# A change to a kernel

A Trainium2 kernel in raw Bass. Each change is traced through the code before it is run; then its result is given, and at the end why.

## The inputs

From the reference program:

~~~python
kernel_name = 'mk_flamingo_gated_d2_seqx_r8_8a2b3d'
~~~

The reference program's inputs, by name, type and shape:

~~~text
x: float32 [16, 64, 256]
ctx_1024: float32 [16, 64, 128]
mask_BxS2_bf1: bool [16, 64]
g_xattn: float32 [2]
g_ffn: float32 [2]
L0_xattn_Wq: float32 [256, 256]
L0_xattn_bq: float32 [256]
L0_xattn_Wk: float32 [128, 256]
L0_xattn_bk: float32 [256]
L0_xattn_Wv: float32 [128, 256]
L0_xattn_bv: float32 [256]
L0_xattn_Wkv_dca: float32 [128, 512]
L0_xattn_bkv_dca: float32 [512]
L0_xattn_qn_w: float32 [16]
L0_xattn_qn_b: float32 [16]
L0_xattn_kn_w: float32 [16]
L0_xattn_kn_b: float32 [16]
L0_xattn_kn_dca_w: float32 [16]
L0_xattn_kn_dca_b: float32 [16]
L0_xattn_Wo: float32 [256, 256]
L0_xattn_bo: float32 [256]
L0_ffn_gate_w: float32 [16, 256]
L0_ffn_Wg: float32 [16, 256, 64]
L0_ffn_Wu: float32 [16, 256, 64]
L0_ffn_Wd: float32 [16, 64, 256]
L0_ffn_sWg: float32 [256, 64]
L0_ffn_sWu: float32 [256, 64]
L0_ffn_sWd: float32 [64, 256]
L0_ffn_shared_gate_w: float32 [256, 1]
L1_xattn_Wq: float32 [256, 2048]
L1_xattn_Wk: float32 [128, 1024]
L1_xattn_Wv: float32 [128, 1024]
L1_xattn_Wo: float32 [2048, 256]
L1_ffn_lut: float32 [16]
L1_ffn_gate_idx: int32 [688, 256]
L1_ffn_up_idx: int32 [688, 256]
L1_ffn_down_idx: int32 [256, 688]
~~~

## The kernel

This version passes the check below. Parts that the changes do not touch are left out, as marked.

~~~python
from contextlib import ExitStack
import numpy as np
import concourse.bass as bass
from concourse import mybir
ALU = mybir.AluOpType
ACT = mybir.ActivationFunctionType
F32 = mybir.dt.float32
F32R = mybir.dt.float32r
BF16 = mybir.dt.bfloat16
I32 = mybir.dt.int32
U32 = mybir.dt.uint32
U8 = mybir.dt.uint8
AX = mybir.AxisListType.X
P = 128
B, S, D = 16, 64, 256
DV = 128
GROUPS = 4
TG = B * S // GROUPS
BG = TG // S
TILES = TG // P
DC = D // P
H0, HD0 = 16, 16
# ... lines 23 to 25 left out
PAIRS0 = 4
E, F, TOPK = 16, 64, 4
EC = E * F // P
# ... lines 29 to 33 left out
INTER, LUT = 688, 16
# ... lines 35 to 38 left out
ROUNDS = (DC * IG, DC * IG, FC * DG)
RMAX = max(ROUNDS)
MASKED = 1e30
NVEC = D + D
# ... lines 43 to 48 stand in the diff
NCONST = P + 2 + E
NSEL = (EC + 1) * P
class Signal:
    def __init__(self, sem, per_group):
        self.sem, self.per_group, self.n = sem, per_group, 0
    def up(self):
        self.n += 1
        return self.sem, 1
    def at(self, g, n):
        return self.sem, g * self.per_group + n
    def last(self, g):
        return self.at(g, self.n)
def build(nc, a):
    ctx = ExitStack()
    with ctx:
        def sb(name, shape, dt=F32):
            return ctx.enter_context(nc.sbuf_tensor(name, shape, dt))[:]
        def sem(name):
            return ctx.enter_context(nc.semaphore(name))
        def signals(phase, **per_group):
            return {k: Signal(sem(f"{phase}_{k}"), n) for k, n in per_group.items()}
        ps = ctx.enter_context(nc.psum_tensor("ps", [P, 8, 512], F32))[:]
# ... lines 71 to 73 left out
        const = sb("const", [P, NCONST])
        ident, parity = const[:, 0:P], const[:, P:P + 2]
        iota = const[:, P + 2:P + 2 + E]
        gates = sb("gates", [P, 4])
        tg = sb("tg", [P, 4])
        expo = sb("expo", [P, TILES])
        lut = sb("lut", [P, LUT])
        lut_step = sb("lut_step", [P, LUT // 2])
        mask_row8 = sb("mask_row8", [1, B * S], U8)
        mask_rows = sb("mask_rows", [1, 2, TG], BF16)
        ones_row = sb("ones_row", [1, P], BF16)
        mask_n8 = sb("mask_n8", [P, GROUPS * TILES], U8)
        mask_n = sb("mask_n", [P, GROUPS * TILES])
# ... lines 87 to 91 left out
        xT_hi = sb("xT_hi", [P, DC, TG], F32R)
# ... lines 93 to 96 left out
        wS_hi = sb("wS_hi", [P, NWS], F32R)
        wS_lo = sb("wS_lo", [P, NWS], F32R)
        stage = sb("stage", [P, GCW])
# ... lines 100 to 107 left out
        workr = sb("workr", [P, 8 * TG + NSEL], F32R)
        def carver(pool):
            at = [0]
            def carve(n):
                at[0] += n
                assert at[0] <= pool.shape[1], at
                return pool[:, at[0] - n:at[0]]
            return carve
        def split_tokens(v):
            return v.rearrange("p c n -> p (c n)")
        def bc_last(v, n):
            return v.unsqueeze(2).broadcast_to([v.shape[0], v.shape[1], n])
# ... lines 120 to 127 stand in the diff
        def wB(w):
            v, n = w.rearrange("p (g n) -> p g n", g=GROUPS), DC * 4 * F
            return (v[:, :, 0:n].rearrange("p g (c n) -> p g c n", c=DC),
                    v[:, :, n:2 * n].rearrange("p g (c n) -> p g c n", c=DC),
# ... lines 132 to 138 left out
        sgu_hi, sd_hi, wr_hi = wS(wS_hi)
        sgu_lo, sd_lo, wr_lo = wS(wS_lo)
        def wF(w):
            n = DC * FC * P
            return (w[:, 0:n].rearrange("p (c n) -> p c n", c=DC), w[:, n:2 * n].rearrange("p (c n) -> p c n", c=DC),
                    w[:, 2 * n:2 * n + FC * D].rearrange("p (c n) -> p c n", c=FC))
# ... lines 145 to 160 stand in the diff
                     combT_done=1, combT_hi=1, combT_lo=1, gu_done=CH, tanh_ready=CH, h1=CH, h2=CH, bc_done=CH,
                     h3=CH, h_hi=CH, h_lo=CH, out_done=1, x_done=TILES, join_done=4, join_hi=4, join_lo=4)
        B_prep_in = sem("B_prep_in")
        C = signals("C", mask_ready=2, ctx_masked=TILES, cx_hi=1, cx_lo=1, q_done=2 * PAIRS1, q_ready=2 * PAIRS1,
                    scores_done=4, maxed=4, shifted=4, exp_ready=4, summed=4, recip_ready=4, probs_ready=4,
                    pT_done=4, pT_hi=4, pT_lo=4, z_done=2 * BG, z_hi=2 * BG, z_lo=2 * BG, out_done=2, x_done=2,
                    bits=4 * 3, level1=8 * 3, chosen=3 * 3, dec_hi=3, dec_lo=3)
        C_nat_in, C_idx_in = sem("C_nat_in"), sem("C_idx_in")
        Dp = signals("D", gu_done=FC, tanh_ready=FC, h1=FC, h3=FC, h_hi=FC, h_lo=FC, out_done=1,
                     x_done=TILES)
        def front_stats(dve, f, g):
            for t in range(TILES):
                nc.vector.bn_stats(stats[:, t, :], x[:, g * TILES + t, :]).then_inc(*front["stat"].up())
            for t in range(TILES):
                dve.wait_ge(*front["stat"].at(f, t + 1))
                dve.sem_inc(waited, 1)
                nc.vector.bn_aggr(mv[:, t, :], stats[:, t, :]).then_inc(*front["stat"].up())
            dve.wait_ge(*front["stat"].at(f, 4))
            nc.vector.tensor_scalar(ve, mv[:, :, 1], 1e-5, None, ALU.add).then_inc(*front["var_ready"].up())
        def front_norm(dve, f, g):
            dve.wait_ge(*front["rstd_ready"].at(f, 1))
            for t in range(TILES):
                nc.vector.tensor_scalar(xn[:, t, :], x[:, g * TILES + t, :], mv[:, t, 0:1], rstd[:, t:t + 1],
                                        ALU.subtract, ALU.mult).then_inc(*front["xn_ready"].up())
# ... lines 185 to 187 left out
        def front_pool(pool, f):
            pool.wait_ge(*front["var_ready"].at(f, 1))
            nc.gpsimd.tensor_tensor(rstd, ve, expo, ALU.pow).then_inc(*front["rstd_ready"].up())
# ... lines 191 to 196 left out
        def front_pe(pe, f, to):
            pe.wait_ge(*front["xn_ready"].at(f, TILES))
            turn(xn, to).then_inc(*front["xT_done"].up())
        def front_upper(act, f, to):
            act.wait_ge(*front["xT_done"].at(f, 1))
            nc.scalar.copy(split_tokens(xT_hi), ps[:, to, :]).then_inc(*front["hi_ready"].up())
        def front_lower(dve, f, to):
            dve.wait_ge(*front["hi_ready"].at(f, 1))
            nc.vector.tensor_tensor(split_tokens(xT_lo), ps[:, to, :], split_tokens(xT_hi).bitcast(F32),
                                    ALU.subtract).then_inc(*front["lo_ready"].up())
# ... lines 207 to 211 left out
        def mm3(out, l_hi, l_lo, r_hi, r_lo, start, stop, loose=False):
            for i, (l, r) in enumerate(((l_hi, r_hi), (l_hi, r_lo), (l_lo, r_hi))):
                last = nc.tensor.matmul(out, l, r, start=start and i == 0, stop=stop and i == 2)
            return last
        take = carver(workA)
        qk = take(TILES * 2 * D)
        qk4 = qk.rearrange("p (t k n) -> p t k n", t=TILES, k=2)
        heads = qk.rearrange("p (h n) -> p h n", n=HD0)
        sq = take(TILES * 2 * D)
        probs = take(TILES * 1024).rearrange("p (t k n) -> p t k n", t=TILES, n=S)
        pT = take(TILES * 1024).rearrange("p (t k n) -> p t k n", t=TILES, n=P)
        vz = take(TILES * 8 * 2 * 32).rearrange("p (t k b n) -> p t k b n", t=TILES, k=8, b=2)
        vec, veck = take(NVEC), take(NVK)
        bq, bo, bkv = vec[:, 0:D], vec[:, D:2 * D], veck
        cols = take(NCOL)
        q_scale, q_shift = take(2), take(2)
        vnext = take(TILES * D).rearrange("p (t n) -> p t n", t=TILES)
# ... lines 229 to 235 stand in the diff
        aT_hi, aT_lo = (take_r(DC * TG).rearrange("p (c n) -> p c n", c=DC) for _ in range(2))
        def ctx_rows(g, lo, hi):
            return ctx_T[:, bass.ds(g * TG, TG)].rearrange("p (b n) -> p b n", b=BG)[:, :, lo:hi]
        def pe_A_kv(pe, n):
            pe.wait_ge(*A["ctx_hi"].at(n, 2))
            pe.wait_ge(*A["ctx_lo"].at(n, 2))
            for t in range(TILES):
                m = [c.rearrange("p b n -> p (b n)")[:, t * P:(t + 1) * P] for c in ctxm]
                mm3(ps[:, 4 + t, :], m[0], m[1], wkv_hi, wkv_lo, True, False)
# ... lines 245 to 254 stand in the diff
            pe.wait_ge(*A["scaled"].at(n, 1))
            for k in range(2):
                for c in range(DC):
                    for t in range(TILES):
                        last = nc.tensor.transpose(ps[:, 4 + k, c * TG + t * P:c * TG + (t + 1) * P],
                                                   qk4[:, t, k, c * P:(c + 1) * P], ident)
                last.then_inc(*A["qT_done"].up())
        def pe_A_scores(pe, n, t):
            pe.wait_ge(*A["kT_ready"].at(n, 2 * PAIRS0))
            pe.wait_ge(*A["qx_ready"].at(n, 2))
            for c in range(DC):
                o = ps[:, 2 * t + c, :].rearrange("p (a b n) -> p a b n", a=PAIRS0, b=2)
# ... lines 267 to 269 left out
                                            kx[:, k], start=True, stop=True)
            last.then_inc(*A["scores_done"].up())
        def act_A_ctx(act, n):
# ... lines 273 to 279 stand in the diff
            nc.scalar.activation(gln, gvar, ACT.Ln).then_inc(*A["act"].up())
            act.wait_ge(*A["act"].at(n, 1))
            nc.scalar.activation(guess, gln, ACT.Exp, scale=-0.5).then_inc(*A["grp_guess"].up())
        def act_A_qk(act, n):
            act.wait_ge(*A["qT_done"].at(n, 1))
            for h in range(2):
                nc.scalar.activation(qx[:, :, h, :], ps[:, 4, :].rearrange("p (k n) -> p k n", n=S), ACT.Identity,
                                     scale=q_scale[:, h:h + 1], bias=q_shift[:, h:h + 1]
                                     ).then_inc(*A["qx_ready"].up())
        def dve_A_ctx(dve, n):
            for i, (lo, hi) in enumerate(PARTS):
                dve.wait_ge(*A["ctx_hi"].at(n, i + 1))
                nc.vector.tensor_tensor(ctxm[2 * i + 1][:, :, lo:hi], ctx_rows(n, lo, hi),
                                        ctxm[2 * i][:, :, lo:hi].bitcast(F32), ALU.subtract
                                        ).then_inc(*A["ctx_lo"].up())
        def dve_A_kv(dve, n):
            for t in range(TILES):
                dve.wait_ge(*A["kv_done"].at(n, t + 1))
                nc.vector.tensor_tensor(qk4[:, t, 1, :], ps[:, 4 + t, 0:D], bkv[:, 0:D],
                                        ALU.add).then_inc(*A["kv_ready"].up())
                nc.vector.tensor_tensor(vnext[:, t, :], ps[:, 4 + t, D:2 * D], bkv[:, D:2 * D],
# ... lines 301 to 332 stand in the diff
            for b in range(2):
                r = slice(S * b, S * b + S)
                nc.vector.tensor_copy(vz[r, :, :, b, :], vnext[r].rearrange("p t (k n) -> p t k n", n=32)
                                      ).then_inc(*A["kv_ready"].up())
        def dve_A_k(dve, n):
            dve.wait_ge(*A["qT_done"].at(n, 2))
            for p in range(PAIRS0):
                for i, (lo, hi) in enumerate(PARTS):
                    r = slice(32 * p, 32 * p + 32)
                    nc.vector.tensor_scalar(kx[r, :, p, lo:hi],
                                            ps[r, 5, :].rearrange("p (k n) -> p k n", n=S)[:, :, lo:hi],
                                            cols[r, 2 + 2 * i:3 + 2 * i], cols[r, 3 + 2 * i:4 + 2 * i],
                                            ALU.mult, ALU.add).then_inc(*A["kT_ready"].up())
# ... lines 346 to 351 left out
        def pe_A_values(pe, g, t):
            pe.wait_ge(*A["pT_ready"].at(g, t + 1))
            if t == 0:
                pe.wait_ge(*A["kv_ready"].at(g, 6))
# ... lines 356 to 371 left out
        def act_A_exp(act, g, t):
            act.wait_ge(*A["shifted"].at(g, 2 * t + 2))
            v = split_tokens(probs[:, t])
            nc.scalar.activation(v, v, ACT.Exp, scale=HD0 ** -0.5).then_inc(*A["exp_ready"].up())
        def act_A_probs(act, g, t):
            act.wait_ge(*A["pT_done"].at(g, t + 1))
            nc.scalar.copy(split_tokens(pT[:, t]), split_tokens(ps[:, 2 * t:2 * t + 2, :])
                           ).then_inc(*A["pT_ready"].up())
        def act_A_an(act, g):
            act.wait_ge(*A["pv_done"].at(g, 1))
            for b in range(2):
                for h in range(2):
                    src = ps[S * h:S * h + S, 6:8, :].rearrange("p t (k b h n) -> p (t k) b h n", b=2, h=2, n=HD0)
                    dst = an[S * b:S * b + S].rearrange("p t (k h n) -> p (t k) h n", k=8, h=2)
                    nc.scalar.copy(dst[:, :, h, :], src[:, :, b, h, :]).then_inc(*A["an_ready"].up())
        def act_A_upper(act, g):
            act.wait_ge(*A["anT_done"].at(g, 1))
            nc.scalar.copy(split_tokens(aT_hi), ps[:, 6, :]).then_inc(*A["an_hi"].up())
        def act_A_prep(act, g):
            act.wait_ge(A_prep_in, g * 16 + 16)
            nc.scalar.copy(wB_hi[:, bass.ds(g * GB, GB)], stage[:, 0:GB]).then_inc(*A["prep_hi"].up())
        def dve_A_shift(dve, g, t):
# ... lines 394 to 398 left out
            for i, (lo, hi) in enumerate(PARTS):
                dve.wait_ge(*A["maxed"].at(g, 2 * t + i + 1))
                nc.vector.tensor_tensor(probs[:, t, :, lo:hi], s[:, :, lo:hi],
                                        bc_last(mxA[:, t, 16 * i:16 * i + 16], hi - lo),
                                        ALU.subtract).then_inc(*A["shifted"].up())
        def dve_A_sum(dve, g, t):
            dve.wait_ge(*A["exp_ready"].at(g, t + 1))
            for i, (lo, hi) in enumerate(PARTS):
                nc.vector.tensor_reduce(smA[:, t, 16 * i:16 * i + 16], probs[:, t, :, lo:hi], AX,
                                        ALU.add).then_inc(*A["summed"].up())
            dve.wait_ge(*A["summed"].at(g, 2 * t + 2))
            nc.vector.reciprocal(rcA[:, t, :], smA[:, t, :]).then_inc(*A["recip_ready"].up())
        def dve_A_lower(dve, g):
            dve.wait_ge(*A["an_hi"].at(g, 1))
            nc.vector.tensor_tensor(split_tokens(aT_lo), ps[:, 6, :], split_tokens(aT_hi).bitcast(F32),
                                    ALU.subtract).then_inc(*A["an_lo"].up())
        def dve_A_add(dve, g):
            dve.wait_ge(*A["o_done"].at(g, 1))
            nc.vector.tensor_tensor(an, ps[:, 7, :].rearrange("p (t n) -> p t n", t=TILES), bc_mid(bo, TILES),
                                    ALU.add).then_inc(*A["o_biased"].up())
            dve.wait_ge(*A["o_biased"].at(g, 1))
            xg = x[:, bass.ds(g * TILES, TILES), :] if not isinstance(g, int) else x[:, g * TILES:(g + 1) * TILES, :]
            nc.vector.scalar_tensor_tensor(out=xg, in0=an, scalar=tg[:, 0:1], in1=xg, op0=ALU.mult,
                                           op1=ALU.add).then_inc(*A["x_done"].up())
        def pool_A_scale(pool, g, t):
            pool.wait_ge(*A["recip_ready"].at(g, t + 1))
            for i, (lo, hi) in enumerate(PARTS):
                v = probs[:, t, :, lo:hi]
                nc.gpsimd.tensor_tensor(v, v, bc_last(rcA[:, t, 16 * i:16 * i + 16], hi - lo),
                                        ALU.mult).then_inc(*A["probs_ready"].up())
        def pool_A_prep(pool, g):
            pool.wait_ge(*A["prep_hi"].at(g, 1))
            nc.gpsimd.tensor_tensor(wB_lo[:, bass.ds(g * GB, GB)], stage[:, 0:GB],
# ... lines 432 to 438 stand in the diff
            pe_A_turn(pe, 0)
            for t in range(TILES):
                pe_A_scores(pe, 0, t)
        def pe_A(pe, g, more):
            n = g + 1
# ... lines 444 to 456 stand in the diff
            pe_A_turn_out(pe, g)
            if more:
                pe_A_scores(pe, n, 0)
            pe_A_out(pe, g)
            if more:
                pe_A_scores(pe, n, 1)
# ... lines 463 to 472 stand in the diff
            if more:
                act_A_ctx(act, n)
# ... lines 475 to 486 stand in the diff
            act_A_an(act, g)
# ... lines 488 to 539 stand in the diff
            sp.dma_start(stage[:, 0:GB], a["wB"][bass.ds(g, 1)].rearrange("o p n -> p (o n)")).then_inc(A_prep_in, 16)
            sp.wait_ge(A_prep_in, g * 16 + 16)
            sp.sem_inc(waited, 1)
            sp.wait_ge(*A["prep_lo"].at(g, 1))
            sp.sem_inc(waited, 1)
        take = carver(work)
        lgs = take(TILES * NL).rearrange("p (t n) -> p t n", t=TILES)
        m8, ixf = (take(TILES * 8).rearrange("p (t n) -> p t n", t=TILES) for _ in range(2))
        ix = take(TILES * 8).bitcast(U32).rearrange("p (t n) -> p t n", t=TILES)
        ex, chosen, wsel = (take(TILES * E).rearrange("p (t n) -> p t n", t=TILES) for _ in range(3))
        comb = take(TILES * (E + 1)).rearrange("p (t n) -> p t n", t=TILES)
# ... lines 551 to 556 left out
        sel = take_r((EC + 1) * P)[0:E + 1].rearrange("p (k n) -> p k n", k=EC + 1)
# ... lines 558 to 574 left out
        def pe_B(pe, g):
# ... lines 576 to 595 left out
            def spread(k):
# ... lines 597 to 600 left out
                nc.tensor.matmul(o, sel[:, k, :], combT_lo, start=False, stop=True).then_inc(*Bp["bc_done"].up())
# ... lines 602 to 647 left out
            down(EC).then_inc(*Bp["out_done"].up())
            pe.wait_ge(*Bp["x_done"].at(g, TILES))
        def act_B(act, g):
# ... lines 651 to 655 left out
            def upper(k):
                act.wait_ge(*Bp["h3"].at(g, k + 1))
                n = rows_B(k)
                nc.scalar.copy(h_hi[k % 3][0:n], h3[k % 3][0:n]).then_inc(*Bp["h_hi"].up())
            def join(r):
                act.wait_ge(*Bp["join_done"].at(g, r + 1))
                w = JOIN[r][0][:, bass.ds(g * HG + 2 * (r % 2), 2), :]
                nc.scalar.copy(w, ps[:, 0, :].rearrange("p (h n) -> p h n", h=2)).then_inc(*Bp["join_hi"].up())
# ... lines 664 to 666 left out
            nc.scalar.activation(sgate, lgs[:, :, E], ACT.Tanh, scale=0.5).then_inc(*Bp["gate_ready"].up())
# ... lines 668 to 671 left out
            nc.scalar.copy(combT_hi, combT).then_inc(*Bp["combT_hi"].up())
# ... lines 673 to 682 left out
        def dve_B(dve, g):
            front_stats(dve, 5 + g, after(g))
            def gated(k):
                n = rows_B(k)
                dve.wait_ge(*Bp["tanh_ready"].at(g, k + 1))
                nc.vector.scalar_tensor_tensor(out=h1[k % 3][0:n], in0=th[k % 3][0:n], scalar=1.0,
                                               in1=gate_of(k)[0:n], op0=ALU.add,
                                               op1=ALU.mult).then_inc(*Bp["h1"].up())
                dve.wait_ge(*Bp["h1"].at(g, k + 1))
                nc.vector.tensor_tensor(h2[k % 3][0:n], h1[k % 3][0:n], up_B(k), ALU.mult).then_inc(*Bp["h2"].up())
            def weighted(k):
# ... lines 694 to 696 left out
                nc.vector.tensor_tensor(h3[k % 3][0:n], h2[k % 3][0:n], spread_of(k)[0:n],
                                        ALU.mult).then_inc(*Bp["h3"].up())
            def join(r):
                dve.wait_ge(*Bp["join_hi"].at(g, r + 1))
                hi, lo = (w[:, bass.ds(g * HG + 2 * (r % 2), 2), :] for w in JOIN[r])
                nc.vector.tensor_tensor(lo, ps[:, 0, :].rearrange("p (h n) -> p h n", h=2),
                                        hi.bitcast(F32), ALU.subtract).then_inc(*Bp["join_lo"].up())
# ... lines 704 to 708 left out
            for t in range(TILES):
                nc.vector.max(m8[:, t, :], lgs[:, t, 0:E]).then_inc(*Bp["dve"].up())
            dve.wait_ge(*Bp["dve"].last(g))
            nc.vector.tensor_tensor(ex, lgs[:, :, 0:E], m8[:, :, 0:1].broadcast_to([P, TILES, E]),
                                    ALU.subtract).then_inc(*Bp["shifted"].up())
            for t in range(TILES):
                nc.vector.max_index(ix[:, t, :], m8[:, t, :], lgs[:, t, 0:E]).then_inc(*Bp["dve"].up())
# ... lines 716 to 722 left out
            nc.vector.tensor_reduce(chosen, eq, AX, ALU.add).then_inc(*Bp["dve"].up())
            dve.wait_ge(*Bp["dve"].last(g))
            dve.wait_ge(*Bp["exp_ready"].at(g, 1))
            nc.vector.tensor_tensor(wsel, ex, chosen, ALU.mult).then_inc(*Bp["dve"].up())
            dve.wait_ge(*Bp["dve"].last(g))
            nc.vector.tensor_reduce(wsum, wsel, AX, ALU.add).then_inc(*Bp["dve"].up())
# ... lines 729 to 731 left out
            nc.vector.tensor_scalar(whalf, wrec, 0.5, None, ALU.mult).then_inc(*Bp["dve"].up())
            dve.wait_ge(*Bp["dve"].last(g))
            nc.vector.tensor_tensor(comb[:, :, 0:E], wsel, bc_last(whalf, E), ALU.mult).then_inc(*Bp["comb_ready"].up())
            dve.wait_ge(*Bp["gate_ready"].at(g, 1))
            nc.vector.tensor_scalar(comb[:, :, E], sgate, 0.25, 0.25, ALU.mult, ALU.add).then_inc(*Bp["comb_ready"].up())
# ... lines 737 to 740 left out
            nc.vector.tensor_tensor(combT_lo, combT, combT_hi.bitcast(F32),
                                    ALU.subtract).then_inc(*Bp["combT_lo"].up())
# ... lines 743 to 753 left out
            dve.wait_ge(*Bp["out_done"].at(g, 1))
# ... lines 755 to 773 left out
        take = carver(work)
# ... lines 775 to 932 left out
        def dve_C(dve, g):
# ... lines 934 to 942 left out
            def shift(u):
                for s in range(2):
# ... lines 945 to 947 left out
                    nc.vector.tensor_reduce(mxC[:, n, :], sc, AX, ALU.max).then_inc(*C["maxed"].up())
# ... lines 949 to 951 left out
                    nc.vector.tensor_tensor(pC[:, s], sc, bc_last(mxC[:, n, :], S),
                                            ALU.subtract).then_inc(*C["shifted"].up())
            def sums(u):
                for s in range(2):
                    n = 2 * u + s
                    dve.wait_ge(*C["exp_ready"].at(g, n + 1))
                    nc.vector.tensor_reduce(smC[:, n, :], pC[:, s], AX, ALU.add).then_inc(*C["summed"].up())
                    dve.wait_ge(*C["summed"].at(g, n + 1))
                    nc.vector.reciprocal(rcC[:, n, :], smC[:, n, :]).then_inc(*C["recip_ready"].up())
            def lower_probs(u):
                for s in range(2):
# ... lines 963 to 965 left out
                    nc.vector.tensor_tensor(lo, ps[:, TURNED[s], :].rearrange("p (j t n) -> p j t n", j=2, t=2),
                                            hi.bitcast(F32), ALU.subtract).then_inc(*C["pT_lo"].up())
            def lower_z(u):
                for k in range(BG):
                    dve.wait_ge(*C["z_hi"].at(g, u * BG + k + 1))
                    nc.vector.tensor_tensor(z_lo[:, :, k * S:(k + 1) * S],
                                            z_of(u * BG + k).rearrange("p (h n) -> p h n", h=HALF),
                                            z_hi[:, :, k * S:(k + 1) * S].bitcast(F32),
                                            ALU.subtract).then_inc(*C["z_lo"].up())
            def add(u):
                dve.wait_ge(*C["out_done"].at(g, u + 1))
# ... lines 977 to 979 left out
                nc.vector.scalar_tensor_tensor(out=xg, in0=ps[:, 2, :].rearrange("p (t n) -> p t n", t=TILES),
                                               scalar=tg[:, 2:3], in1=xg, op0=ALU.mult,
                                               op1=ALU.add).then_inc(*C["x_done"].up())
# ... lines 983 to 1007 left out
            nc.vector.tensor_tensor(split_tokens(cx_lo), split_tokens(ctx_n), split_tokens(cx_hi).bitcast(F32),
                                    ALU.subtract).then_inc(*C["cx_lo"].up())
# ... lines 1010 to 1026 left out
        def pool_C(pool, g):
            front_pool(pool, 9 + g)
            def scale(u):
                for s in range(2):
                    n = 2 * u + s
                    pool.wait_ge(*C["recip_ready"].at(g, n + 1))
                    nc.gpsimd.tensor_tensor(pC[:, s], pC[:, s], bc_last(rcC[:, n, :], S),
                                            ALU.mult).then_inc(*C["probs_ready"].up())
            def level1(r):
# ... lines 1036 to 1040 left out
                for j in range(POOL_LEVEL1):
                    nc.gpsimd.tensor_scalar(lev[:, j, 0:n], bits[:, 0, 0:n], lut_step[:, j:j + 1],
                                            lut[:, 2 * j:2 * j + 1], ALU.mult, ALU.add).then_inc(*C["level1"].up())
            def lower(r):
                pool.wait_ge(*C["dec_hi"].at(g, r + 1))
                nc.gpsimd.tensor_tensor(decoded((fg_lo, fu_lo, fd_lo), g, r), shape_r(lev[:, 0, 0:ROUNDS[r]], r),
                                        decoded((fg_hi, fu_hi, fd_hi), g, r).bitcast(F32),
                                        ALU.subtract).then_inc(*C["dec_lo"].up())
# ... lines 1049 to 1069 left out
        take = carver(work)
# ... lines 1071 to 1075 left out
        def pe_D(pe, g, more):
# ... lines 1077 to 1102 left out
            down(FC - 1).then_inc(*Dp["out_done"].up())
            pe.wait_ge(*Dp["x_done"].at(g, TILES))
        def act_D(act, g, more):
# ... lines 1106 to 1110 left out
            def upper(k):
                n = rows_D(k)
                act.wait_ge(*Dp["h3"].at(g, k + 1))
                nc.scalar.copy(fh_hi[k % 3][0:n], fh3[k % 3][0:n]).then_inc(*Dp["h_hi"].up())
# ... lines 1115 to 1122 left out
        def dve_D(dve, g, more):
            if more:
                front_dve(dve, 13 + g, g + 1)
            for k in range(FC):
                n = rows_D(k)
                dve.wait_ge(*Dp["tanh_ready"].at(g, k + 1))
                nc.vector.scalar_tensor_tensor(out=fh1[k % 3][0:n], in0=fth[k % 3][0:n], scalar=1.0,
                                               in1=gate_of(k)[0:n], op0=ALU.add,
                                               op1=ALU.mult).then_inc(*Dp["h1"].up())
                dve.wait_ge(*Dp["h1"].at(g, k + 1))
                nc.vector.scalar_tensor_tensor(out=fh3[k % 3][0:n], in0=fh1[k % 3][0:n], scalar=0.5,
                                               in1=up_of(k)[0:n], op0=ALU.mult,
                                               op1=ALU.mult).then_inc(*Dp["h3"].up())
            if more:
                front_lower(dve, 13 + g, 0)
            dve.wait_ge(*Dp["out_done"].at(g, 1))
            for t in range(TILES):
                xt = x[:, g * TILES + t, :]
                nc.vector.scalar_tensor_tensor(out=xt, in0=ps[:, 6 + t, 0:D], scalar=tg[:, 3:4], in1=xt,
                                               op0=ALU.mult, op1=ALU.add).then_inc(*Dp["x_done"].up())
            dve.wait_ge(*Dp["x_done"].at(g, TILES))
        def pool_D(pool, g, more):
            if more:
                front_pool(pool, 13 + g)
            for k in range(FC):
                n = rows_D(k)
                pool.wait_ge(*Dp["h_hi"].at(g, k + 1))
                nc.gpsimd.tensor_tensor(fh_lo[k % 3][0:n], fh3[k % 3][0:n], fh_hi[k % 3][0:n].bitcast(F32),
                                        ALU.subtract).then_inc(*Dp["h_lo"].up())
            pool.wait_ge(*Dp["x_done"].at(g, TILES))
        def sp_D(sp, g):
            sp.wait_ge(*Dp["x_done"].at(g, TILES))
            sp.dma_start(a["out"][bass.ds(g * TILES, TILES)].rearrange("t p n -> p t n"),
                         x[:, bass.ds(g * TILES, TILES), :]).then_inc(out_done, 16)
# ... lines 1157 to 1182 stand in the diff
                sp_C(sp, g)
            with sp.Fori(0, GROUPS) as g:
                sp_D(sp, g)
            sp.wait_ge(out_done, 16 * GROUPS)
# ... lines 1187 to 1199 stand in the diff
                pe_C(pe, g)
            pe.wait_ge(*C["dec_lo"].last(GROUPS - 1))
            with pe.Fori(0, GROUPS - 1) as g:
                pe_D(pe, g, True)
# ... lines 1204 to 1227 stand in the diff
                act_D(act, g, True)
# ... lines 1229 to 1252 stand in the diff
            dve_A(dve, GROUPS - 1, False)
            dve.wait_ge(const_in, 16)
            with dve.Fori(0, GROUPS) as g:
                dve_B(dve, g)
            pad = [w[:, :, INTER:FC * P].bitcast(F32) for w in (fg_hi, fg_lo, fu_hi, fu_lo)]
            for w in pad:
                nc.vector.memset(w, 0.0).then_inc(setup_dve, 1)
# ... lines 1260 to 1264 left out
        @block.gpsimd
        def _(pool):
            nc.gpsimd.memset(expo, -0.5).then_inc(setup_pool, 1)
# ... lines 1268 to 1280 stand in the diff
                pool_D(pool, g, True)
            pool_D(pool, GROUPS - 1, False)
        for name, phase, times in (("A", A, 2), ("B", Bp, 1), ("C", C, 1), ("D", Dp, 2)):
            for key, s in phase.items():
                assert s.n == times * s.per_group, (name, key, s.n, s.per_group)
def laid_out(i):
    f = {}
    f["x"] = i["x"].reshape(GROUPS * TILES, P, D)
    c = i["ctx_1024"].reshape(B * S, DV)
    f["ctx_T"] = c.T
    f["ctx_n"] = c.reshape(GROUPS * TILES, P, DV)
    def chunks(w):
        return w.reshape(-1, P, w.shape[1]).transpose(1, 0, 2).reshape(P, -1)
# ... lines 1294 to 1300 stand in the diff
    f["cols"] = np.stack([np.tile(i[f"L0_xattn_{n}"], P // HD0)
                          for n in ("qn_w", "qn_b", "kn_w", "kn_b", "kn_dca_w", "kn_dca_b")], axis=1)
    f["gates"] = np.stack([i["g_xattn"], i["g_ffn"]], axis=1).reshape(-1)
    parts = []
    for w in (i["L0_ffn_Wg"], i["L0_ffn_Wu"]):
        parts.append(w.reshape(GROUPS, 4, DC, P, F).transpose(0, 3, 2, 1, 4).reshape(GROUPS, P, -1))
    parts.append(i["L0_ffn_Wd"].reshape(GROUPS, 2, P, D).transpose(0, 2, 1, 3).reshape(GROUPS, P, -1))
    f["wB"] = np.concatenate(parts, axis=2)
    sgu = chunks(np.concatenate([i["L0_ffn_sWg"], i["L0_ffn_sWu"]], axis=1))
    sd = np.concatenate([i["L0_ffn_sWd"], np.zeros_like(i["L0_ffn_sWd"])])
    router = np.concatenate([i["L0_ffn_gate_w"].T, i["L0_ffn_shared_gate_w"],
# ... lines 1312 to 1318 left out
    up = [i[n].T.reshape(DC, P, GROUPS, IG).transpose(2, 1, 0, 3).reshape(GROUPS, P, -1)
          for n in ("L1_ffn_gate_idx", "L1_ffn_up_idx")]
# ... lines 1321 to 1327 left out
    const = np.zeros((P, NCONST), np.float32)
# ... lines 1329 to 1333 left out
    sel = np.zeros((E + 1, EC + 1, P), np.float32)
# ... lines 1335 to 1351 left out
~~~

## The check

Each version is built for the chip and then run in the instruction-level simulator with its race detector on. The run must end, and the outputs must be finite and agree with the reference within bounds. A version can fail by a data race, a semaphore race, a deadlock, NaN or inf, wrong values, a read of memory that it has not written, or a refusal by the build. The simulator fills memory that was never written with NaN and refuses most reads of bytes that still belong to an earlier tile. The race detector takes semaphore waits and drains, with what follows from them, as order. Queue order serves between TensorE's matmuls and transposes, except in the row-tile case below; on another engine it does not order a compute instruction's write after an earlier compute instruction's read, whatever the distance. It also counts as data races, when nothing orders them, two engines on one PSUM bank and 32-partition quadrant, reads included; two matmuls from different row tiles of one tiling mode into one bank and quadrant; and two Pool instructions in which different Q7 cores both read or both write the same 16 partitions, the cores being counted from each operand's start partition. A wait on an engine's compute instruction covers its earlier compute instructions. Most reads of SBUF or PSUM bytes last written under another tensor's name are refused, padding included.

## Change 1, to the kernel above

~~~diff
--- before.py
+++ after.py
@@ -43,6 +43,7 @@
 NVK = 2 * D
 NCOL = 6
 NWA = 2 * DC * D + 4 * D
+NWC = DC * D + 2 * D
 GB = 2 * DC * 4 * F + 2 * D
 NWS = DC * 2 * F + D + DC * NL
 GCW = HG * D + HG // 2 * 2 * DV + HG * D
@@ -120,8 +121,9 @@
         def bc_mid(v, n):
             return v.unsqueeze(1).broadcast_to([v.shape[0], n, v.shape[1]])
         def wA(w):
-            return (w[:, 0:DC * D].rearrange("p (c n) -> p c n", c=DC), w[:, DC * D:DC * D + 2 * D],
-                    w[:, DC * D + 2 * D:DC * D + 4 * D], w[:, DC * D + 4 * D:NWA].rearrange("p (c n) -> p c n", c=DC))
+            kv = w[:, DC * D:DC * D + 4 * D].rearrange("p (j i n) -> p i j n", i=2, j=2)
+            return (w[:, 0:DC * D].rearrange("p (c n) -> p c n", c=DC), kv[:, 0], kv[:, 1],
+                    w[:, DC * D + 4 * D:NWA].rearrange("p (c n) -> p c n", c=DC))
         wA_hi, wA_lo = shared_r[:, 0:NWA], shared_r[:, NWA:2 * NWA]
         wq_hi, wkv_hi, wkvd_hi, wo_hi = wA(wA_hi)
         wq_lo, wkv_lo, wkvd_lo, wo_lo = wA(wA_lo)
@@ -145,16 +147,17 @@
         fg_hi, fu_hi, fd_hi = wF(wB_hi)
         fg_lo, fu_lo, fd_lo = wF(wB_lo)
         waited = sem("waited")
-        const_in, gates_in, x_in, ctxT_in, vec_in, lut_in, mask_in = (
-            sem(n) for n in ("const_in", "gates_in", "x_in", "ctxT_in", "vec_in", "lut_in", "mask_in"))
-        wA_in, wS_in, sel_in, setup_pool, setup_act, setup_dve, out_done = (
-            sem(n) for n in ("wA_in", "wS_in", "sel_in", "setup_pool", "setup_act", "setup_dve", "out_done"))
+        const_in, gates_in, x0_in, x_in, ctxT_in, vec_in, lut_in, mask_in = (
+            sem(n) for n in ("const_in", "gates_in", "x0_in", "x_in", "ctxT_in", "vec_in", "lut_in", "mask_in"))
+        wA1_in, wA2_in, wS_in, sel_in, setup_pool, setup_act, setup_dve, out_done = (
+            sem(n) for n in ("wA1_in", "wA2_in", "wS_in", "sel_in", "setup_pool", "setup_act", "setup_dve", "out_done"))
         front = signals("front", stat=4, var_ready=1, rstd_ready=1, xn_ready=2, xT_done=1, hi_ready=1, lo_ready=1)
-        A = signals("A", dve=6, act=1, ctx_hi=2, ctx_lo=2, kv_done=2, q_done=1, kv_ready=6, q_ready=1,
-                    centred=1, squared=1, grp_var=1, grp_guess=1, scaled=1, qT_done=2, kT_ready=2 * PAIRS0,
+        A = signals("A", dve=4, act=1, ctx_hi=2, ctx_lo=2, kv_done=2, q_done=1, kv_ready=6, q_ready=1,
+                    squared=1, grp_var=1, grp_guess=1, scaled=1, qT_done=2, kT_ready=2 * PAIRS0,
                     qx_ready=2, scores_done=2, maxed=4, shifted=4, exp_ready=2, summed=4, recip_ready=2,
                     probs_ready=4, pT_done=2, pT_ready=2, pv_done=1, an_ready=4, anT_done=1, an_hi=1, an_lo=1,
                     o_done=1, o_biased=1, x_done=1, prep_hi=1, prep_lo=1)
+        centred, wA_hi_ready, wA_lo_ready = sem("centred"), sem("wA_hi_ready"), sem("wA_lo_ready")
         A_prep_in = sem("A_prep_in")
         CH = EC + 1
         Bp = signals("B", dve=12, logits_done=1, shifted=1, exp_ready=1, gate_ready=1, comb_ready=2,
@@ -229,7 +232,7 @@
         kx = take(DC * BG * PAIRS0 * S).rearrange("p (k a n) -> p k a n", a=PAIRS0, n=S)
         qx = take(2 * DC * TG).rearrange("p (k h n) -> p k h n", h=2, n=S)
         an = take(TILES * D).rearrange("p (t n) -> p t n", t=TILES)
-        gsum, gmean, gssq, gvar, gln, guess, gsq, gfix, grs = (take(64) for _ in range(9))
+        gsum, gssq, gvar, gln, guess, gsq, gfix, grs = (take(64) for _ in range(8))
         mxA, smA, rcA = (take(64).rearrange("p (t n) -> p t n", t=TILES) for _ in range(3))
         take_r = carver(workAr)
         ctxm = [take_r(TG).rearrange("p (b n) -> p b n", b=BG) for _ in range(4)]
@@ -245,10 +248,9 @@
                 mm3(ps[:, 4 + t, :], m[2], m[3], wkvd_hi, wkvd_lo, False, True).then_inc(*A["kv_done"].up())
         def pe_A_q(pe, n):
             x_split(pe, n)
-            pe.wait_ge(*A["kv_ready"].at(n, 2))
             for t in range(TILES):
                 for c in range(DC):
-                    last = mm3(ps[:, 4, t * D:(t + 1) * D], xT_hi[:, c, t * P:(t + 1) * P],
+                    last = mm3(ps[:, 6, t * D:(t + 1) * D], xT_hi[:, c, t * P:(t + 1) * P],
                                xT_lo[:, c, t * P:(t + 1) * P], wq_hi[:, c, :], wq_lo[:, c, :], c == 0, c == DC - 1)
             last.then_inc(*A["q_done"].up())
         def pe_A_turn(pe, n):
@@ -273,7 +275,8 @@
             for i, (lo, hi) in enumerate(PARTS):
                 nc.scalar.copy(ctxm[2 * i][:, :, lo:hi], ctx_rows(n, lo, hi)).then_inc(*A["ctx_hi"].up())
         def act_A_square(act, n):
-            act.wait_ge(*A["centred"].at(n, 1))
+            act.wait_ge(*A["kv_ready"].at(n, 4))
+            act.wait_ge(*A["q_ready"].at(n, 1))
             nc.scalar.activation(sq, qk, ACT.Square).then_inc(*A["squared"].up())
         def act_A_guess(act, n):
             act.wait_ge(*A["grp_var"].at(n, 1))
@@ -301,32 +304,24 @@
                                         ALU.add).then_inc(*A["kv_ready"].up())
         def dve_A_q(dve, n):
             dve.wait_ge(*A["q_done"].at(n, 1))
-            nc.vector.tensor_tensor(qk4[:, :, 0, :], ps[:, 4, :].rearrange("p (t n) -> p t n", t=TILES),
+            nc.vector.tensor_tensor(qk4[:, :, 0, :], ps[:, 6, :].rearrange("p (t n) -> p t n", t=TILES),
                                     bc_mid(bq, TILES), ALU.add).then_inc(*A["q_ready"].up())
-        def dve_A_mean(dve, n):
-            dve.wait_ge(*A["kv_ready"].at(n, 4))
-            dve.wait_ge(*A["q_ready"].at(n, 1))
-            nc.vector.tensor_reduce(gsum, heads, AX, ALU.add).then_inc(*A["dve"].up())
-            dve.wait_ge(*A["dve"].at(n, 1))
-            nc.vector.tensor_scalar(gmean, gsum, 1.0 / HD0, None, ALU.mult).then_inc(*A["dve"].up())
-            dve.wait_ge(*A["dve"].at(n, 2))
-            nc.vector.tensor_tensor(heads, heads, bc_last(gmean, HD0), ALU.subtract).then_inc(*A["centred"].up())
         def dve_A_var(dve, n):
             dve.wait_ge(*A["squared"].at(n, 1))
             nc.vector.tensor_reduce(gssq, sq.rearrange("p (h n) -> p h n", n=HD0), AX, ALU.add
                                     ).then_inc(*A["dve"].up())
-            dve.wait_ge(*A["dve"].at(n, 3))
+            dve.wait_ge(*A["dve"].at(n, 1))
             nc.vector.tensor_scalar(gvar, gssq, 1.0 / HD0, 1e-6, ALU.mult, ALU.add).then_inc(*A["grp_var"].up())
         def dve_A_scale(dve, n):
             dve.wait_ge(*A["grp_guess"].at(n, 1))
             nc.vector.tensor_tensor(gsq, guess, guess, ALU.mult).then_inc(*A["dve"].up())
-            dve.wait_ge(*A["dve"].at(n, 4))
+            dve.wait_ge(*A["dve"].at(n, 2))
             nc.vector.scalar_tensor_tensor(out=gfix, in0=gsq, scalar=-0.5, in1=gvar, op0=ALU.mult,
                                            op1=ALU.mult).then_inc(*A["dve"].up())
-            dve.wait_ge(*A["dve"].at(n, 5))
+            dve.wait_ge(*A["dve"].at(n, 3))
             nc.vector.scalar_tensor_tensor(out=grs, in0=gfix, scalar=1.5, in1=guess, op0=ALU.add,
                                            op1=ALU.mult).then_inc(*A["dve"].up())
-            dve.wait_ge(*A["dve"].at(n, 6))
+            dve.wait_ge(*A["dve"].at(n, 4))
             nc.vector.tensor_tensor(heads, heads, bc_last(grs, HD0), ALU.mult).then_inc(*A["scaled"].up())
         def dve_A_values(dve, n):
             dve.wait_ge(*A["kv_ready"].at(n, 4))
@@ -432,7 +427,7 @@
                                     wB_hi[:, bass.ds(g * GB, GB)].bitcast(F32), ALU.subtract
                                     ).then_inc(*A["prep_lo"].up())
         def pe_A_start(pe):
-            front_pe(pe, 0, 6)
+            front_pe(pe, 0, 7)
             pe_A_kv(pe, 0)
             pe_A_q(pe, 0)
             front_pe(pe, 1, 7)
@@ -444,13 +439,13 @@
             if more:
                 pe_A_kv(pe, n)
                 pe_A_q(pe, n)
+                front_pe(pe, g + 2, 7)
             pe_A_probs(pe, g, 0)
             if more:
-                front_pe(pe, g + 2, 7)
+                pe.wait_ge(*A["q_ready"].at(n, 1))
             pe_A_values(pe, g, 0)
             pe_A_probs(pe, g, 1)
             if more:
-                pe.wait_ge(*A["q_ready"].at(n, 1))
                 pe_A_turn(pe, n)
                 pe.wait_ge(*front["lo_ready"].at(g + 2, 1))
             pe_A_values(pe, g, 1)
@@ -463,10 +458,14 @@
             pe.wait_ge(*A["x_done"].at(g, 1))
         def act_A_start(act):
             act_A_ctx(act, 0)
-            front_upper(act, 0, 6)
+            front_upper(act, 0, 7)
             front_upper(act, 1, 7)
             act_A_square(act, 0)
             act_A_guess(act, 0)
+            act.wait_ge(wS_in, 16)
+            nc.scalar.copy(wS_hi, stage[:, GB:GB + NWS]).then_inc(setup_act, 1)
+            act.wait_ge(sel_in, 16)
+            nc.scalar.copy(sel.rearrange("p k n -> p (k n)"), stage[0:E + 1, 0:NSEL]).then_inc(setup_act, 1)
             act_A_qk(act, 0)
         def act_A(act, g, more):
             n = g + 1
@@ -475,12 +474,12 @@
             act_A_prep(act, g)
             act_A_exp(act, g, 0)
             if more:
+                front_upper(act, g + 2, 7)
+            act_A_exp(act, g, 1)
+            act_A_probs(act, g, 0)
+            if more:
                 act_A_square(act, n)
-            act_A_probs(act, g, 0)
-            act_A_exp(act, g, 1)
-            if more:
                 act_A_guess(act, n)
-                front_upper(act, g + 2, 7)
             act_A_probs(act, g, 1)
             if more:
                 act_A_qk(act, n)
@@ -488,52 +487,83 @@
             act_A_upper(act, g)
             act.wait_ge(*A["x_done"].at(g, 1))
         def dve_A_start(dve):
+            for i, v in enumerate((stage[:, 0:NWC], bq, bkv[:, 0:D])):
+                if i < 2:
+                    dve.wait_ge(*((wA1_in, 16), (vec_in, 16 * 6))[i])
+                n = v.shape[1] // HD0
+                h, mean = v.rearrange("p (h n) -> p h n", n=HD0), gsum[:, 0:n]
+                nc.vector.tensor_reduce(mean, h, AX, ALU.add).then_inc(centred, 1)
+                dve.wait_ge(centred, 3 * i + 1)
+                nc.vector.tensor_scalar(mean, mean, 1.0 / HD0, None, ALU.mult).then_inc(centred, 1)
+                dve.wait_ge(centred, 3 * i + 2)
+                nc.vector.tensor_tensor(h, h, bc_last(mean, HD0), ALU.subtract).then_inc(centred, 1)
+                dve.wait_ge(centred, 3 * i + 3)
+            dve.wait_ge(x0_in, 16)
             front_dve(dve, 0, 0)
+            dve.wait_ge(wA_hi_ready, 1)
+            nc.vector.tensor_tensor(wA_lo[:, NWC:], stage[:, NWC:NWA], wA_hi[:, NWC:].bitcast(F32),
+                                    ALU.subtract).then_inc(wA_lo_ready, 1)
+            dve.wait_ge(wA_hi_ready, 2)
+            nc.vector.tensor_tensor(wA_lo[:, 0:NWC], stage[:, 0:NWC], wA_hi[:, 0:NWC].bitcast(F32),
+                                    ALU.subtract).then_inc(wA_lo_ready, 1)
+            dve.wait_ge(ctxT_in, 16)
+            dve.wait_ge(setup_pool, 4)
             dve_A_ctx(dve, 0)
-            front_lower(dve, 0, 6)
+            front_lower(dve, 0, 7)
+            dve.wait_ge(const_in, 16)
+            nc.vector.tensor_scalar(q_scale, parity, cols[:, 0:1], None, ALU.mult).then_inc(setup_dve, 1)
+            nc.vector.tensor_scalar(q_shift, parity, cols[:, 1:2], None, ALU.mult).then_inc(setup_dve, 1)
             dve_A_kv(dve, 0)
+            dve_A_q(dve, 0)
             dve_A_values(dve, 0)
-            dve_A_q(dve, 0)
+            dve.wait_ge(x_in, 16)
             front_dve(dve, 1, 1)
-            dve_A_mean(dve, 0)
+            dve_A_var(dve, 0)
             front_lower(dve, 1, 7)
-            dve_A_var(dve, 0)
             dve_A_scale(dve, 0)
+            dve.wait_ge(lut_in, 16)
+            lp = lut.rearrange("p (j b) -> p j b", b=2)
+            nc.vector.tensor_tensor(lut_step, lp[:, :, 1], lp[:, :, 0], ALU.subtract).then_inc(setup_dve, 1)
+            dve.wait_ge(mask_in, 32)
+            nc.vector.tensor_copy(mask_n, mask_n8).then_inc(setup_dve, 1)
+            nc.vector.memset(ones_row, 1.0).then_inc(setup_dve, 1)
             dve_A_k(dve, 0)
+            dve.wait_ge(setup_act, 1)
+            nc.vector.tensor_tensor(wS_lo, stage[:, GB:GB + NWS], wS_hi.bitcast(F32),
+                                    ALU.subtract).then_inc(setup_dve, 1)
         def dve_A(dve, g, more):
             n = g + 1
             if more:
                 dve_A_ctx(dve, n)
+                front_stats(dve, g + 2, (g + 2) % GROUPS)
             dve_A_shift(dve, g, 0)
             if more:
+                front_norm(dve, g + 2, (g + 2) % GROUPS)
                 dve_A_kv(dve, n)
             dve_A_sum(dve, g, 0)
             if more:
                 dve_A_q(dve, n)
-                dve_A_mean(dve, n)
             dve_A_shift(dve, g, 1)
             if more:
+                front_lower(dve, g + 2, 7)
+            dve_A_sum(dve, g, 1)
+            if more:
                 dve_A_var(dve, n)
-                front_stats(dve, g + 2, (g + 2) % GROUPS)
-                front_norm(dve, g + 2, (g + 2) % GROUPS)
-            dve_A_sum(dve, g, 1)
-            if more:
                 dve_A_scale(dve, n)
-                front_lower(dve, g + 2, 7)
                 dve_A_k(dve, n)
             dve_A_lower(dve, g)
+            if more:
+                dve_A_values(dve, n)
             dve_A_add(dve, g)
-            if more:
-                dve_A_values(dve, n)
             dve.wait_ge(*A["x_done"].at(g, 1))
         def pool_A_start(pool):
             front_pool(pool, 0)
             front_pool(pool, 1)
         def pool_A(pool, g, more):
+            if more:
+                front_pool(pool, g + 2)
             pool_A_prep(pool, g)
             pool_A_scale(pool, g, 0)
-            if more:
-                front_pool(pool, g + 2)
             pool_A_scale(pool, g, 1)
             pool.wait_ge(*A["x_done"].at(g, 1))
         def sp_A(sp, g):
@@ -1157,26 +1187,29 @@
         block = ctx.enter_context(nc.Block())
         @block.sync
         def _(sp):
-            sp.dma_start(x, a["x"].rearrange("t p n -> p t n")).then_inc(x_in, 16)
-            sp.dma_start(stage[:, 0:NWA], a["wA"]).then_inc(wA_in, 16)
+            xr = a["x"].rearrange("t p n -> p t n")
+            sp.dma_start(stage[:, 0:NWC], a["wA"][:, 0:NWC]).then_inc(wA1_in, 16)
+            sp.dma_start(x[:, 0:TILES, :], xr[:, 0:TILES, :]).then_inc(x0_in, 16)
+            sp.dma_start(stage[:, NWC:NWA], a["wA"][:, NWC:NWA]).then_inc(wA2_in, 16)
+            sp.dma_start(const, a["const"]).then_inc(const_in, 16)
             sp.dma_start(ctx_T, a["ctx_T"]).then_inc(ctxT_in, 16)
-            sp.dma_start(const, a["const"]).then_inc(const_in, 16)
             sp.dma_start(vec, a["vec"].partition_broadcast(P)).then_inc(vec_in, 16)
             for b in range(2):
                 for (lo, hi), v in zip(PARTS, (a["vec_main"], a["vec_last"])):
                     sp.dma_start(veck[b * S + lo:b * S + hi, :], v.partition_broadcast(hi - lo)).then_inc(vec_in, 16)
             sp.dma_start(cols, a["cols"]).then_inc(vec_in, 16)
+            sp.dma_start(x[:, TILES:, :], xr[:, TILES:, :]).then_inc(x_in, 16)
             sp.dma_start(gates, a["gates"].partition_broadcast(P)).then_inc(gates_in, 16)
             sp.dma_start(lut, a["lut"].partition_broadcast(P)).then_inc(lut_in, 16)
             sp.dma_start(mask_row8, a["mask_row"]).then_inc(mask_in, 16)
             sp.dma_start(mask_n8, a["mask_n"]).then_inc(mask_in, 16)
-            sp.wait_ge(setup_dve, 2)
+            sp.wait_ge(wA_lo_ready, 2)
             sp.dma_start(stage[:, GB:GB + NWS], a["wS"]).then_inc(wS_in, 16)
             sp.dma_start(stage[0:E + 1, 0:NSEL], a["sel"]).then_inc(sel_in, 16)
-            sp.wait_ge(setup_act, 4)
+            sp.wait_ge(setup_act, 2)
             with sp.Fori(0, GROUPS) as g:
                 sp_A(sp, g)
-            sp.wait_ge(setup_dve, 5)
+            sp.wait_ge(setup_dve, 6)
             with sp.Fori(0, GROUPS) as g:
                 sp_B(sp, g)
             with sp.Fori(0, GROUPS) as g:
@@ -1187,13 +1220,13 @@
         @block.tensor
         def _(pe):
             pe.wait_ge(const_in, 16)
-            pe.wait_ge(setup_dve, 2)
+            pe.wait_ge(wA_lo_ready, 2)
             pe_A_start(pe)
             with pe.Fori(0, GROUPS - 1) as g:
                 pe_A(pe, g, True)
             pe_A(pe, GROUPS - 1, False)
-            pe.wait_ge(setup_dve, 5)
-            pe.wait_ge(setup_act, 4)
+            pe.wait_ge(setup_dve, 6)
+            pe.wait_ge(setup_act, 2)
             with pe.Fori(0, GROUPS) as g:
                 pe_B(pe, g)
             with pe.Fori(0, GROUPS) as g:
@@ -1204,24 +1237,22 @@
             pe_D(pe, GROUPS - 1, False)
         @block.scalar
         def _(act):
-            act.wait_ge(wA_in, 16)
-            nc.scalar.copy(wA_hi, stage[:, 0:NWA]).then_inc(setup_act, 1)
-            act.wait_ge(gates_in, 16)
-            nc.scalar.activation(tg, gates, ACT.Tanh).then_inc(setup_act, 1)
-            act.wait_ge(wS_in, 16)
-            nc.scalar.copy(wS_hi, stage[:, GB:GB + NWS]).then_inc(setup_act, 1)
-            act.wait_ge(sel_in, 16)
-            nc.scalar.copy(sel.rearrange("p k n -> p (k n)"), stage[0:E + 1, 0:NSEL]).then_inc(setup_act, 1)
+            act.wait_ge(wA2_in, 16)
+            nc.scalar.copy(wA_hi[:, NWC:], stage[:, NWC:NWA]).then_inc(wA_hi_ready, 1)
+            act.wait_ge(centred, 6)
+            nc.scalar.copy(wA_hi[:, 0:NWC], stage[:, 0:NWC]).then_inc(wA_hi_ready, 1)
             act.wait_ge(ctxT_in, 16)
             act.wait_ge(const_in, 16)
             act.wait_ge(setup_pool, 4)
             act_A_start(act)
+            act.wait_ge(gates_in, 16)
+            nc.scalar.activation(tg, gates, ACT.Tanh).then_inc(setup_act, 1)
             with act.Fori(0, GROUPS - 1) as g:
                 act_A(act, g, True)
             act_A(act, GROUPS - 1, False)
             with act.Fori(0, GROUPS) as g:
                 act_B(act, g)
-            act.wait_ge(setup_dve, 2)
+            act.wait_ge(setup_dve, 6)
             with act.Fori(0, GROUPS) as g:
                 act_C(act, g)
             with act.Fori(0, GROUPS - 1) as g:
@@ -1229,24 +1260,6 @@
             act_D(act, GROUPS - 1, False)
         @block.vector
         def _(dve):
-            dve.wait_ge(setup_act, 1)
-            nc.vector.tensor_tensor(wA_lo, stage[:, 0:NWA], wA_hi.bitcast(F32), ALU.subtract).then_inc(setup_dve, 1)
-            dve.wait_ge(lut_in, 16)
-            lp = lut.rearrange("p (j b) -> p j b", b=2)
-            nc.vector.tensor_tensor(lut_step, lp[:, :, 1], lp[:, :, 0], ALU.subtract).then_inc(setup_dve, 1)
-            dve.wait_ge(mask_in, 32)
-            nc.vector.tensor_copy(mask_n, mask_n8).then_inc(setup_dve, 1)
-            nc.vector.memset(ones_row, 1.0).then_inc(setup_dve, 1)
-            dve.wait_ge(setup_act, 3)
-            nc.vector.tensor_tensor(wS_lo, stage[:, GB:GB + NWS], wS_hi.bitcast(F32),
-                                    ALU.subtract).then_inc(setup_dve, 1)
-            dve.wait_ge(x_in, 16)
-            dve.wait_ge(ctxT_in, 16)
-            dve.wait_ge(vec_in, 16 * 6)
-            dve.wait_ge(setup_pool, 4)
-            dve.wait_ge(const_in, 16)
-            nc.vector.tensor_scalar(q_scale, parity, cols[:, 0:1], None, ALU.mult).then_inc(setup_dve, 1)
-            nc.vector.tensor_scalar(q_shift, parity, cols[:, 1:2], None, ALU.mult).then_inc(setup_dve, 1)
             dve_A_start(dve)
             with dve.Fori(0, GROUPS - 1) as g:
                 dve_A(dve, g, True)
@@ -1268,13 +1281,14 @@
             nc.gpsimd.memset(workAr[:, 0:4 * TG].bitcast(F32), 0.0).then_inc(setup_pool, 1)
             nc.gpsimd.memset(kx.rearrange("p k a n -> p (k a n)"), 0.0).then_inc(setup_pool, 1)
             nc.gpsimd.memset(vz.rearrange("p t k b n -> p (t k b n)"), 0.0).then_inc(setup_pool, 1)
+            pool.wait_ge(setup_pool, 4)
             pool_A_start(pool)
             with pool.Fori(0, GROUPS - 1) as g:
                 pool_A(pool, g, True)
             pool_A(pool, GROUPS - 1, False)
             with pool.Fori(0, GROUPS) as g:
                 pool_B(pool, g)
-            pool.wait_ge(setup_dve, 2)
+            pool.wait_ge(setup_dve, 6)
             with pool.Fori(0, GROUPS) as g:
                 pool_C(pool, g)
             with pool.Fori(0, GROUPS - 1) as g:
@@ -1294,7 +1308,8 @@
     def by_head(w):
         return w.reshape(w.shape[:-1] + (H0, 2, HD0)).swapaxes(-3, -2).reshape(w.shape)
     wkv = by_head(np.concatenate([i["L0_xattn_Wk"], i["L0_xattn_Wv"]], axis=1))
-    f["wA"] = np.concatenate([chunks(i["L0_xattn_Wq"]), wkv, i["L0_xattn_Wkv_dca"], chunks(i["L0_xattn_Wo"])], axis=1)
+    wkv = np.stack([wkv.reshape(DV, 2, D), i["L0_xattn_Wkv_dca"].reshape(DV, 2, D)], axis=2).reshape(DV, -1)
+    f["wA"] = np.concatenate([chunks(i["L0_xattn_Wq"]), wkv, chunks(i["L0_xattn_Wo"])], axis=1)
     f["vec"] = np.concatenate([i["L0_xattn_bq"], i["L0_xattn_bo"]])
     bkv = by_head(np.concatenate([i["L0_xattn_bk"], i["L0_xattn_bv"]]))
     f["vec_main"], f["vec_last"] = bkv, i["L0_xattn_bkv_dca"]
~~~

### Trace

Step 1. Hunks in order.
- NWC = 2·256 + 512 = 1024 is added.
- wA views: kv becomes `"p (j i n) -> p i j n"`.
- Semaphores: x0_in, wA1_in, wA2_in, centred, wA_hi_ready, wA_lo_ready; A dve 6 to 4; A centred dropped.
- gmean dropped.
- q moves from PSUM bank 4 to 6, and the kv_ready wait goes.
- square waits on kv_ready and q_ready; dve_A_mean is removed.
- Front 0 moves to bank 7; PE, ACT, DVE and Pool orders change in start and loop.
- wS, sel and tg work moves; setup_dve now counts 6, setup_act 3.
- DMAs are split; Pool waits on its own memsets; host wA is restacked.

Step 2. Does the algebra hold? Host: `wkv.reshape(DV, 2, D)` and the dca matrix are stacked on axis 2, giving (j, i, D) with j = k/v and i = main/dca. Device kv[:, 0] is [P, 2, 256], j outer with step 512. Columns 0:NWC hold Wq (two chunks of 256) and both k halves, 64 runs of 16. The v halves stay out. The head mean is linear, so centring weights, bq and bkv[:, 0:D] equals centring q and k. The dca bias is centred too, because veck holds both parts in its rows. The values agree.

Step 3. Is the moving operand legal? Output ps[:, 4+t, :] has 512 fp32, one bank; rhs has 2·256 = 512 elements in one partition. Sizes match, with a contiguous inner run of 256. Whether the builder wants equal ranks is not printed; nothing shown forbids it.

Step 4. Centring loop. i=0 waits `wA1_in, 16`, reduces stage into gsum[:, 0:64], waits centred 1, scales, waits 2, subtracts, waits 3. i=1 waits vec_in 96 (1 + 4 + 1 DMAs) and runs 4, 5, 6 on 16 heads; i=2 runs 7, 8, 9. Each gsum rewrite follows the wait on its last read. ACT's `centred, 6` is past 3, so stage[:, 0:NWC] is final. DVE alone increments centred.

Step 5. Weights. ACT copies columns 1024:2048 after wA2_in (ready 1), then 0:1024 (ready 2). DVE subtracts after each, raising wA_lo_ready to 2. PE waits for 2. SP also waits for 2 before overwriting stage with wS and sel, and ACT's reads precede that through wA_hi_ready. sel takes 9·128 = 1152 columns, below GB = 1536, so it does not overlap wS. SP waits `setup_act, 2`, which follows both copies, before sp_A writes 0:GB. wS_lo still reads from GB up; sp_B is held by setup_dve 6. That stage chain is closed.

Step 6. setup_dve: q_scale 1, q_shift 2, lut_step 3, mask_n 4, ones_row 5, wS_lo 6. The waits for 6 are met. Pads then add four; no printed line waits on them by number, and left-out waits cannot be judged.

Step 7. tg is now computed after act_A_start, and no DVE wait on setup_act 3 is printed. Can dve_A_add(0) read it early? dve_A_lower waits on an_hi(0), an ACT instruction after tg, and that covers earlier ACT instructions. Ordered. q_scale is read by act_A_qk after qT_done, which follows scaled, which follows the DVE writes.

Step 8. Pool: `pool.wait_ge(setup_pool, 4)` orders expo before pow. DVE takes setup_pool 4 before it writes ctxm, and therefore before vz and kx. ACT waits for it too.

Step 9. x. Group 0 waits x0_in; groups 1 to 3 wait x_in before front 1. At g=2, front 4 reads group 0, written by dve_A_add(0), whose x_done DVE awaited.

Step 10. Start banks. Front 0 is in 7, kv in 4 and 5, q in 6. Front 1 reuses bank 7 after pe_A_q(0), which begins with x_split; its body is left out, but q needs xT_lo of the same front. DVE reads bank 6 in dve_A_q(0); PE next writes 6 in pe_A_q(1), after pe_A_turn(0) waited scaled(0). Turn writes 4 and 5 after scaled, hence after kv was read.

Step 11. Loop banks, middle trip g=1. pe_A_q(2) writes 6; the an, aT and lower reads of trip 0 are behind x_done(0). front_pe(3, 7) writes 7, with dve_A_add(0) behind x_done(0). `pe.wait_ge(*A["q_ready"].at(n, 1))` now stands before values(g, 0), and lo_ready(g+2) before values(g, 1). The value body is partly left out; act_A_an reads 6:8 by t, consistent with bank 6+t. kv(2) writes 4 and 5 after scores(1) waited kT_ready and qx_ready.

Step 12. Deadlock trial for a trip.
- DVE: ctx, stats, shift0, norm, kv, sum0, q, shift1, lower(g+2), sum1, var, scale, k, lower, values, add.
- ACT: ctx, prep, exp0, upper(g+2), exp1, probs0, square, guess, probs1, qk.
- PE: kv, q, front, probs0, q_ready, values0, probs1, turn.

norm needs Pool's rstd, and front_pool is first in pool_A. upper needs front_pe, whose xn comes before DVE's kv. exp1 needs shift1, which needs only q_done. guess needs var, after exp1. turn needs scale, after guess; ACT's probs1 needs only PE probs1, issued before turn. No cycle. In start, var(0) needs squared(0), after upper(1), which needs front_dve(1), issued earlier on DVE. At g=3 the more-branches drop out.

Step 13. Write-after-read on one engine. mv and stats: front_lower(f-1) waited hi_ready, which follows xT_done and xn_ready. xn likewise. vnext: after dve_A_values(0), DVE waits on its own later stat; in the loop o_biased covers it. vz is rewritten before add now, but dve_A_lower waited an_hi(g), behind pv_done. xT_hi: xT_done(g+2) is on PE after q(n). xT_lo follows hi_ready. sq, gvar and grs are each behind grp_var, grp_guess or qT_done.

Step 14. Counts. A dve: 1 in var, 3 in scale, 4 per group, 8 over two tracings; waits are 1 to 4. kv_ready is 4+2 = 6. The printed assertions hold. Last trip g=3: values and k are skipped, x_done is waited.

Step 15. Weighing. No race, cycle or miscount follows from the printed lines. The riskiest new access is q in bank 6 beside values(g, 0), closed by the earlier q_ready(n) wait; tg is next, closed by an_hi. Remaining doubt is the moving operand's rank and left-out waits. The forecast is a pass.

Verdict before the run: it passes the check (chance of passing: 86 in 100).

### Result

The version passed the check.

## Why change 1 passed

A near version failed with a data race:

~~~text
RaceCondition: Single-core race (core 0)
READ(expo) without proper synchronization with prior op WRITE(expo) which is Pool instruction #5, but this READ is only synchronized with Pool instructions through #4.
Prior Instruction I-2864 :  PL Memset out=[dt.float32@expo_set:[[2, 128], [1, 2]]] mode=Const constant=3204448256  update:S[setup_pool]++1
Current Instruction I-2869 :  PL TensorTensor wait:S[front_var_ready]>=1 out=[dt.float32@rstd_set:[[2, 128], [1, 2]]] in=[dt.float32@ve_set:[[2, 128], [1, 2]], dt.float32@expo_set:[[2, 128], [1, 2]]] op=AluOpType.pow  update:S[front_rstd_ready]++1
~~~

From that version to this one:

~~~diff
--- before.py
+++ after.py
@@ -488,8 +488,7 @@
             act.wait_ge(*A["x_done"].at(g, 1))
         def dve_A_start(dve):
-            dve.wait_ge(vec_in, 16 * 6)
             for i, v in enumerate((stage[:, 0:NWC], bq, bkv[:, 0:D])):
-                if i == 0:
-                    dve.wait_ge(wA1_in, 16)
+                if i < 2:
+                    dve.wait_ge(*((wA1_in, 16), (vec_in, 16 * 6))[i])
                 n = v.shape[1] // HD0
                 h, mean = v.rearrange("p (h n) -> p h n", n=HD0), gsum[:, 0:n]
@@ -1283,4 +1282,5 @@
             nc.gpsimd.memset(kx.rearrange("p k a n -> p (k a n)"), 0.0).then_inc(setup_pool, 1)
             nc.gpsimd.memset(vz.rearrange("p t k b n -> p (t k b n)"), 0.0).then_inc(setup_pool, 1)
+            pool.wait_ge(setup_pool, 4)
             pool_A_start(pool)
             with pool.Fori(0, GROUPS - 1) as g:
~~~

The easiest place to break is Pool's first `pow`. In the old kernel DVE ran `dve.wait_ge(setup_pool, 4)` before `dve_A_start`, so `front["var_ready"]` already implied that the memset of `expo` was done.

The change moves that wait behind `front_dve(dve, 0, 0)`. DVE can now raise `var_ready` with no link to Pool's memsets, and `front_pool` waits only on `var_ready` before reading `expo`. The added `pool.wait_ge(setup_pool, 4)` before `pool_A_start(pool)` restores the order.

The near version lacks that line. Its message names the pair: I-2864, the `expo` memset, is Pool instruction #5, and I-2869, the TensorTensor with `pow`, is synchronised only through #4. The other difference, where DVE waits for `vec_in`, gives no order against Pool.

The deciding rule comes from the message and the stated check: Pool's queue order alone does not make its own earlier write visible. The Trainium skill's GPSIMD page warns of stale reads when a different Q7 core wrote the partitions. Here both operands cover 128 partitions, so that page does not show harm for this pair.

The q product in bank 6 is kept apart from the value products by PE's wait on `A["q_ready"]` for n before `pe_A_values(pe, g, 0)`.

On a chip. No chip run of this version is shown, and a pass in the simulator leaves that open.

The trace in hindsight. The forecast was right. Step 8 decided the place where the near version fails: "orders expo before pow". It did not say why the wait had become necessary, and step 15 ranked bank 6 and `tg` as riskier.

Step 12 is false in "which needs only q_done": before `dve_A_shift(dve, g, 1)` DVE also passes `dve_A_sum(dve, g, 0)`, which waits for `exp_ready`, and the shift itself waits for `maxed`. ACT issues exp0 before exp1, so no cycle arises.

The recounts hold: 9 `centred` increments, 6 on `setup_dve` before the pads, 4 on A's `dve` per group. The result settles step 3's doubt about the operand's rank. Steps 6, 10 and 11 rested partly on left-out lines.

To carry over. When a start-up wait on one engine moves behind the signal it raises for another, check which initialisations that signal used to cover, the receiving engine's own memsets included.
